# A change to a kernel

A Trainium2 kernel in raw Bass. Each change is traced through the code before it is run; then its result is given, and at the end why.

## The inputs

The reference program's inputs, by name, type and shape:

~~~text
x: float32 [4, 512, 512]
ctx_1024: float32 [4, 512, 256]
L0_xattn_in_proj_w: float32 [512, 256]
L0_xattn_conv_w: float32 [512, 4]
L0_xattn_conv_b: float32 [512]
L0_xattn_x_proj_w: float32 [48, 512]
L0_xattn_dt_proj_w: float32 [512, 16]
L0_xattn_dt_proj_b: float32 [512]
L0_xattn_A_log: float32 [512, 16]
L0_xattn_D: float32 [512]
L0_ffn_wa: float32 [512, 16]
L0_ffn_rg: float32 [16, 512, 256]
L0_ffn_rgb: float32 [16, 256]
L0_ffn_rw1: float32 [16, 512, 256]
L0_ffn_rb1: float32 [16, 256]
L0_ffn_rw2: float32 [16, 256, 512]
L0_ffn_rb2: float32 [16, 512]
L0_ffn_sg: float32 [2, 512, 256]
L0_ffn_sgb: float32 [2, 256]
L0_ffn_sw1: float32 [2, 512, 256]
L0_ffn_sb1: float32 [2, 256]
L0_ffn_sw2: float32 [2, 256, 512]
L0_ffn_sb2: float32 [2, 512]
~~~

## The kernel

This version passes the check below. Parts that the changes do not touch are left out, as marked.

~~~python
from contextlib import ExitStack
import concourse.bass as bass
from concourse import mybir
F32 = mybir.dt.float32
I32 = mybir.dt.int32
U32 = mybir.dt.uint32
ALU = mybir.AluOpType
ACT = mybir.ActivationFunctionType
AX_X = mybir.AxisListType.X
P = 128
BANK = 512
B, L, D = 4, 512, 512
DM, DI, DS, DR, DC = 256, 512, 16, 16, 4
E, SH, F, TOPK = 16, 2, 256, 2
T = B * L
NT = T // P
LT = L // P
EC = DI // P
KC = D // P
MC = DM // P
FC = F // P
STEPS = B * DS
NBLK = (T * TOPK + E * (P - 1)) // P
SLOTS = 3
RING = 4
XD = DR + 2 * DS
EPS = 1e-5
def kernel_body(nc, x, ctx_t, in_proj_t, conv_w, conv_b, x_proj_t, dt_proj_t, dt_b,
                               a_log, d_skip, wa, r_up, r_b1, r_down, r_b2, s_up, s_bg, s_b1,
                               s_down, s_b2, out):
    xn_dram = nc.dram_tensor("xn_scratch", [T + P, D], F32, kind="Internal").ap()
    pair_dram = nc.dram_tensor("pair_of_slot", [NBLK * P, 2], F32, kind="Internal").ap()
    with ExitStack() as ctx:
        def sb(name, shape, dt=F32):
            return ctx.enter_context(nc.sbuf_tensor(name, shape, dt))
        def sem(name):
            return ctx.enter_context(nc.semaphore(name))
        ps = ctx.enter_context(nc.psum_tensor("ps", [P, 8, BANK], F32))
# ... lines 39 to 43 left out
        def view(region, start, *shape):
            n = 1
            for s in shape:
                n *= s
            v = region[:, start:start + n]
            if len(shape) == 2:
                v = v.rearrange("p (a b) -> p a b", b=shape[1])
            if len(shape) == 3:
                v = v.rearrange("p (a b c) -> p a b c", b=shape[1], c=shape[2])
            return v
        ctx_sb = view(rt, 0, MC, T)
        inp_sb = view(rt, MC * T, MC, DI)
        u = view(ru, 0, B, EC * L).rearrange("p b (e l) -> p b e l", l=L)
        delta = view(rd, 0, EC, T)
        du_t = view(rt, 0, NT, DI)
        x_dbl = view(rt, 3 * T, B, L)
        d_u = view(r0, 4096, 2, EC, L)
        no_rows = view(rd, 7680, D)
        conv = view(r0, 8192, 4, L)
        e_abs = view(r0, 0, 2, EC, L)
        one_e = view(r0, 4096, 2, EC, L)
        PROJ_BANK = DT_BANK = (0, 1, 4, 5)
        TURN_BANK = (6, 7, 2, 3)
# ... lines 67 to 69 left out
        MAC = LT - 1
# ... lines 71 to 73 left out
        SIDE_BANK = (4, 5, 6, 7)
# ... lines 75 to 91 left out
        before = sb("before", [P, P])
# ... lines 93 to 100 left out
        bc = sb("bc", [P, NT, XD])
        bcol = sb("bcol", [P, 2, LT])
        wa_sb = sb("wa_sb", [P, KC, E])
        sbg_sb = sb("sbg_sb", [P, SH, FC])
        sb1_sb = sb("sb1_sb", [P, SH, FC])
        sb2_sb = sb("sb2_sb", [P, SH, D])
        stats = sb("stats", [P, 4, 6])
        meanvar = sb("meanvar", [P, 4, 2])
        rstd = sb("rstd", [P, 4])
        shift = sb("shift", [P, 4])
        var_eps = sb("var_eps", [P, 4])
        stats2 = sb("stats2", [P, 4, 6])
        meanvar2 = sb("meanvar2", [P, 4, 2])
        var_eps2 = sb("var_eps2", [P, 4])
        rstd2 = sb("rstd2", [P, 4])
        minus_half = sb("minus_half", [P, 4])
        sg = sb("sg", [P, 2, L])
        prod = sg
        aff = sb("aff", [P, NT, E])
        top = sb("top", [P, NT, 8])
        topi = sb("topi", [P, NT, 8], U32)
        topf = sb("topf", [P, NT, TOPK])
        cnt_blk = sb("cnt_blk", [P, E])
        wsum = sb("wsum", [P, NT])
        pair = sb("pair", [P, TOPK, NT, 2])
        pad_i = sb("pad_i", [NBLK, P], I32)
        iota_i = sb("iota_i", [P, 48], I32)
        iota_f = sb("iota_f", [P, 48])
        tok_i = sb("tok_i", [P, NT], I32)
        tok_f = sb("tok_f", [P, NT])
        hot = sb("hot", [P, TOPK, NT, E])
        member = sb("member", [P, NT, E])
        full = sb("full", [P, E, E])
        nblk = sb("nblk", [P, E])
        blk_end = sb("blk_end", [P, E])
        slot_base = sb("slot_base", [P, E])
        place = sb("place", [P, NT, E])
        picked = sb("picked", [P, TOPK, NT, E])
        slot_f = sb("slot_f", [P, TOPK, NT])
        slot = sb("slot", [P, TOPK, NT], U32)
        blk_cmp = sb("blk_cmp", [P, NBLK, E])
        blk_f = sb("blk_f", [P, NBLK])
        blk_e = sb("blk_e", [P, NBLK], I32)
        blk_new = sb("blk_new", [P, NBLK])
        blk_run = sb("blk_run", [P, NBLK])
        blk_load = sb("blk_load", [P, NBLK], I32)
        blk_slot = sb("blk_slot", [P, NBLK], I32)
        pair_r = sb("pair_r", [NBLK, P, 2])
        ids = sb("ids", [P, NBLK], U32)
        row_w = sb("row_w", [P, NBLK])
        names = """
        waits_passed loaded_first loaded_scan loaded_bias loaded_b2 loaded_shared loaded_sdown id_zero
        ctx_0 ctx_1 ctx_2 ctx_3
        consts_zeroed consts_made dskip_made alog_exp nega_made
        proj_ready conv_first conv_tap conv_done u_ready
        xd_ready xd_copied bc_ready bc_copied dt_ready relu_made abs_made exp_made onep_made lost_made
        ln_made relu_less relu_less_v delta_ready du_made du_last dut_ready dut_copied_a dut_copied_v dsk_ready dsk_copied
        decay_zeroed decay_ready bcol_ready dbut_ready dbu_ready state_ready st_ready mac_done prod_made prod_added
        x_even x_odd ln1_stat ln1_aggr ln1_var ln1_rstd ln1_ready gate_ready gt_ready gated x1_ready
        ln2_stat ln2_aggr ln2_var ln2_rstd xn_ready xnt_ready xnt_copied base_xn base_ready logits_ready
        xn_even_stored xn_odd_stored b2s_made
        aff_ready top_made topi_made topf_made hot_made member_made rank_ready count_ready
        cnt_made full_made nblk_made end_made base_made place_made picked_made slotf_made slots_ready
        wsum_made wrec_made weights_ready
        blkc_made blkf_made blkm_made new_made run_made blocks_ready pair_made ids_stored ids_loaded idst_ready ids_ready
        base_stored pad_stored weights_moved
        sh_ready sg_ready sy_ready so_ready so_added
        up_0 up_1 up_2 up_3 down_0 down_1 down_2 down_3 xg_0 xg_1 xg_2 xg_3 xgt_ready xgt_copied h_ready
        hb_ready hg_ready hy_ready hyt_ready hyt_copied o_ready yb_ready y_ready y_even y_odd
        """.split()
        S = {n: sem(n) for n in names}
        def tile(tensor, t):
            return tensor[:, bass.ds(t, 1)].rearrange("p o n -> p (o n)")
        def since(eng, semaphore, count):
            if not (isinstance(count, int) and count <= 0):
                eng.wait_ge(semaphore, count)
        def wait_apart(eng, semaphore, count):
            eng.wait_ge(semaphore, count)
            eng.sem_inc(S["waits_passed"], 1)
        block = ctx.enter_context(nc.Block())
        ds = bass.ds
        @block.sync
        def _(sp):
            s = S
            sp.dma_start(inp_sb, in_proj_t).then_inc(s["loaded_first"], 16)
            sp.dma_start(convw_sb[:], conv_w).then_inc(s["loaded_first"], 16)
            sp.dma_start(convb_sb[:], conv_b).then_inc(s["loaded_first"], 16)
            for b in range(B):
                sp.dma_start(ctx_sb[:, :, b * L:(b + 1) * L], ctx_t[:, :, b * L:(b + 1) * L]).then_inc(s[f"ctx_{b}"], 16)
            sp.dma_start(xproj_sb[:], x_proj_t).then_inc(s["loaded_scan"], 16)
            sp.dma_start(dtproj_sb[:], dt_proj_t).then_inc(s["loaded_scan"], 16)
            sp.dma_start(dtb_sb[:], dt_b).then_inc(s["loaded_scan"], 16)
            sp.dma_start(dskip_sb[:], d_skip).then_inc(s["loaded_scan"], 16)
            sp.dma_start(nega[:], a_log).then_inc(s["loaded_scan"], 16)
            sp.dma_start(wa_sb[:], wa).then_inc(s["loaded_shared"], 16)
            sp.dma_start(sbg_sb[:], s_bg).then_inc(s["loaded_shared"], 16)
            sp.dma_start(sb1_sb[:], s_b1).then_inc(s["loaded_shared"], 16)
            sp.dma_start(sb2_sb[:], s_b2.unsqueeze(0).to_broadcast([P, SH, D])).then_inc(s["loaded_shared"], 16)
            sp.wait_ge(s["u_ready"], NT)
            sp.dma_start(xb[0], x[0]).then_inc(s["x_even"], 16)
            sp.wait_ge(s["dut_ready"], NT)
            sp.dma_start(sup_sb, s_up).then_inc(s["loaded_shared"], 16)
            sp.wait_ge(s["mac_done"], MAC * STEPS)
            sp.dma_start(xb[1], x[1]).then_inc(s["x_odd"], 16)
            sp.dma_start(sdown_sb, s_down).then_inc(s["loaded_sdown"], 16)
            sp.dma_start(b1_all, r_b1.unsqueeze(0).to_broadcast([P, E, 2 * F])).then_inc(s["loaded_bias"], 16)
            for b in range(B):
                if b + 2 < B:
                    sp.wait_ge(s["x1_ready"], (b + 1) * LT)
                    sp.wait_ge(s["gate_ready"], (b + 1) * EC)
                    sp.dma_start(xb[b % 2], x[b + 2]).then_inc(s["x_odd" if b % 2 else "x_even"], 16)
                for lt in range(LT):
                    t = b * LT + lt
                    sp.wait_ge(s["xn_ready"], t + 1)
                    sp.dma_start(xn_dram[t * P:(t + 1) * P, :], xn[b % 2][:, lt, :]).then_inc(s["xn_odd_stored" if b % 2 else "xn_even_stored"], 16)
            sp.wait_ge(s["blocks_ready"], 2)
            sp.wait_ge(s["base_ready"], NT)
# ... lines 218 to 220 left out
            def load(weights, r_weights, loaded, j, r):
                e = sp.value_load(blk_e[0:1, ds(j, 1)], min_val=0, max_val=E - 1)
                new = sp.value_load(blk_load[0:1, ds(j, 1)], min_val=0, max_val=1)
                slot_j = sp.value_load(blk_slot[0:1, ds(j, 1)], min_val=0, max_val=SLOTS - 1)
                sp.dma_start(weights[:, ds(slot_j, 1)], r_weights[ds(e, 1)], cond=new).then_inc(s[f"{loaded}_{r}"], 16)
            def load_up(j, r):
                if not isinstance(j, int) or j >= SLOTS:
                    wait_apart(sp, s["h_ready"], j - SLOTS + 1)
                load(up_w, r_up, "up", j, r)
            def load_down(j, r):
                if not isinstance(j, int) or j >= SLOTS:
                    wait_apart(sp, s["o_ready"], j - SLOTS + 1)
                load(down_w, r_down, "down", j, r)
# ... lines 234 to 248 left out
                for r in range(RING):
                    load_up(RING * jj + r + 2, (r + 2) % RING)
                    load_down(RING * jj + r, r)
            for j in range((NBLK - 2) // RING * RING, NBLK):
                if j + 2 < NBLK:
                    load_up(j + 2, (j + 2) % RING)
                load_down(j, j % RING)
        @block.gpsimd
        def _(pool):
            s = S
            pool.memset(ident[:], 0.0).then_inc(s["consts_zeroed"], 1)
            pool.memset(ones[:], 1.0).then_inc(s["consts_zeroed"], 1)
            pool.memset(pair_r[:], 0.0).then_inc(s["consts_zeroed"], 1)
            pool.memset(no_rows, 0.0).then_inc(s["consts_zeroed"], 1)
            pool.iota(pad_i[:], [[1, P]], base=T, channel_multiplier=0).then_inc(s["consts_zeroed"], 1)
            pool.memset(minus_half[:], -0.5).then_inc(s["consts_zeroed"], 1)
            pool.wait_ge(s["consts_zeroed"], 6)
            pool.affine_select(out=ident[:], in_=ident[:], compare_op=ALU.not_equal, fill=1.0, base=0,
                               pattern=[[-1, P]], channel_multiplier=1).then_inc(s["consts_made"], 1)
            pool.affine_select(out=before[:], in_=ones[:], compare_op=ALU.is_gt, fill=0.0, base=0,
                               pattern=[[1, P]], channel_multiplier=-1).then_inc(s["consts_made"], 1)
            pool.iota(iota_i[:], [[1, 48]], base=0, channel_multiplier=0).then_inc(s["consts_made"], 1)
            pool.iota(tok_i[:], [[P, NT]], base=0, channel_multiplier=1).then_inc(s["consts_made"], 1)
            pool.tensor_copy(pair_r[:, :, 0], pad_i[:]).then_inc(s["consts_made"], 1)
            pool.wait_ge(s["consts_made"], 5)
            pool.dma_start(xn_dram[T:T + P, :], no_rows).then_inc(s["pad_stored"], 16)
            pool.dma_start(out[T:T + P, :], no_rows).then_inc(s["pad_stored"], 16)
            pool.dma_start(pair_dram.rearrange("(j p) o -> j (p o)", p=P),
                           pair_r[:].rearrange("j p o -> j (p o)")).then_inc(s["id_zero"], 16)
            pool.tensor_copy(iota_f[:], iota_i[:]).then_inc(s["consts_made"], 1)
            pool.tensor_copy(tok_f[:], tok_i[:]).then_inc(s["consts_made"], 1)
            pool.wait_ge(s["loaded_scan"], 16 * 5)
            for b in range(B):
                pool.wait_ge(s["u_ready"], EC * (b + 1))
                since(pool, s["dsk_ready"], LT * (b - 1))
                for ec in range(EC):
                    pool.tensor_scalar(d_u[:, b % 2, ec], u[:, b, ec], dskip_sb[:, ec:ec + 1], 1.0,
                                       ALU.mult, ALU.mult).then_inc(s["dskip_made"], 1)
            def less_lost(b):
                pool.wait_ge(s["lost_made"], b + 1)
                pool.wait_ge(s["relu_made"], EC * (b + 1))
                d = delta[:, :, b * L:(b + 1) * L]
                pool.tensor_tensor(d, d, e_abs[:, b % 2], ALU.subtract).then_inc(s["relu_less"], 1)
            def delta_u(b):
                pool.wait_ge(s["delta_ready"], b + 1)
                pool.wait_ge(s["xd_ready"], b + 1)
                pool.wait_ge(s["dskip_made"], EC * (b + 1))
                pool.tensor_tensor(u[:, b], delta[:, :, b * L:(b + 1) * L], u[:, b], ALU.mult).then_inc(s["du_made"], 1)
            def rstd_first(b):
                pool.wait_ge(s["ln1_var"], b + 1)
                since(pool, s["gate_ready"], EC * b)
                pool.tensor_tensor(rstd[:], var_eps[:], minus_half[:], ALU.pow).then_inc(s["ln1_rstd"], 1)
            less_lost(0)
            rstd_first(0)
            less_lost(1)
            delta_u(0)
            delta_u(1)
            delta_u(2)
            pool.wait_ge(s["dut_copied_a"], NT // 4)
            pool.wait_ge(s["dut_copied_v"], NT // 4)
            pool.wait_ge(s["bc_copied"], B)
            def turned_products(b, n, half):
                k = b * DS + n
                since(pool, s["dbu_ready"], EC * (k - 1))
                pool.tensor_copy(bcol[:, half], bc[:, b * LT:(b + 1) * LT, ds(n + DR, 1)].rearrange(
                    "p t o -> p (t o)")).then_inc(s["bcol_ready"], 1)
                wait_apart(pool, s["bcol_ready"], k + 1)
                for lt in range(LT):
                    pool.tensor_scalar(dbu_t[:, half, lt], du_t[:, b * LT + lt], bcol[:, half, lt:lt + 1],
                                       1.0, ALU.mult, ALU.mult).then_inc(s["dbut_ready"], 1)
            def add_product(b, n, half):
                k = b * DS + n
                wait_apart(pool, s["prod_made"], k + 1)
                since(pool, s["prod_added"], k)
                pool.tensor_tensor(acc[:, b * LT + MAC], acc[:, b * LT + MAC], prod[:, half], ALU.add).then_inc(s["prod_added"], 1)
            LAG = 3
            for b in range(B):
                if b == 1:
                    pool.wait_ge(s["dut_copied_a"], NT // 2)
                    pool.wait_ge(s["dut_copied_v"], NT // 2)
                for n in range(4):
                    turned_products(b, n, n % 2)
                    k = b * DS + n - LAG
                    if k >= 0:
                        add_product(k // DS, k % DS, k % 2)
                with pool.Fori(2, DS // 2) as nn:
                    for half in range(2):
                        turned_products(b, 2 * nn + half, half)
                        add_product(b, 2 * nn + half - LAG, 1 - half)
            for n in range(DS - LAG, DS):
                add_product(B - 1, n, n % 2)
            pool.wait_ge(s["loaded_shared"], 16 * 5)
            pool.tensor_tensor(sb2_sb[:, 0], sb2_sb[:, 0], sb2_sb[:, 1], ALU.add).then_inc(s["b2s_made"], 1)
            pool.wait_ge(s["b2s_made"], 1)
            def rstd_second(b):
                pool.wait_ge(s["ln2_var"], b + 1)
                pool.tensor_tensor(rstd2[:], var_eps2[:], minus_half[:], ALU.pow).then_inc(s["ln2_rstd"], 1)
            def base(b):
                for lt in range(LT):
                    t = b * LT + lt
                    pool.wait_ge(s["xn_ready"], t + 1)
                    pool.tensor_tensor(acc[:, t], acc[:, t], xn[b % 2][:, lt], ALU.add).then_inc(s["base_xn"], 1)
                    pool.wait_ge(s["base_xn"], t + 1)
                    pool.tensor_tensor(acc[:, t], acc[:, t], sb2_sb[:, 0], ALU.add).then_inc(s["base_ready"], 1)
            rstd_second(0)
            for b in range(1, B):
                rstd_first(b)
                base(b - 1)
                rstd_second(b)
            base(B - 1)
            pool.wait_ge(s["slots_ready"], 1)
            pool.wait_ge(s["pair_made"], 1)
            pool.wait_ge(s["weights_ready"], TOPK)
            pool.wait_ge(s["id_zero"], 16)
# ... lines 363 to 371 left out
            def fetch(j):
                pool.indirect_dma_start(out=xg[:, j % RING], out_offset=None, in_=xn_dram,
                                        in_offset=bass.IndirectOffsetOnAxis(ids[:, j:j + 1], 0)).then_inc(
                                            s[f"xg_{j % RING}"], 16)
# ... lines 376 to 382 left out
            BEHIND = 4
            for i in range(NBLK + BEHIND):
# ... lines 385 to 391 left out
                if j > 0:
                    pool.wait_ge(s["y_even" if j % 2 else "y_odd"], 16 * ((j + 1) // 2))
                pool.indirect_dma_start(out=out, out_offset=bass.IndirectOffsetOnAxis(ids[:, j:j + 1], 0),
                                        in_=y_sb[:, j % 2], in_offset=None, compute_op=ALU.add).then_inc(
                                            s["y_odd" if j % 2 else "y_even"], 16)
            pool.wait_ge(s["y_even"], 16 * ((NBLK + 1) // 2))
            pool.wait_ge(s["y_odd"], 16 * (NBLK // 2))
        @block.scalar
        def _(act):
# ... lines 401 to 407 left out
            def last_tap(i):
                act.wait_ge(s["proj_ready"], i + 1)
                since(act, s["u_ready"], i - 3)
                act.activation(conv[:, i % 4], ps[:, PROJ_BANK[i % 4]], ACT.Identity, bias=convb_sb[:, i % EC:i % EC + 1],
                               scale=convw_sb[:, i % EC, DC - 1:DC]).then_inc(s["conv_first"], 1)
            def silu(i):
                b, ec = i // EC, i % EC
                act.wait_ge(s["conv_done"], i + 1)
                act.activation(u[:, b, ec], conv[:, i % 4], ACT.Silu).then_inc(s["u_ready"], 1)
            def copy_x_dbl(b):
                act.wait_ge(s["xd_ready"], b + 1)
                act.copy(x_dbl[0:XD, b], ps[0:XD, 2]).then_inc(s["xd_copied"], 1)
            def copy_bc(b):
                act.wait_ge(s["bc_ready"], b + 1)
                act.copy(bc[:, b * LT:(b + 1) * LT].rearrange("p t c -> p (t c)"),
                         ps[:, 3, 0:LT * XD]).then_inc(s["bc_copied"], 1)
            def copy_d_u(t):
                act.wait_ge(s["dsk_ready"], t + 1)
                act.copy(acc[:, t], ps[:, 6 + t % 2]).then_inc(s["dsk_copied"], 1)
            def copies(b, part):
                if part == 1:
                    copy_x_dbl(b)
                    copy_d_u(LT * b)
                if part == 2:
                    copy_d_u(LT * b + 1)
                    copy_bc(b)
                if part == 3:
                    copy_d_u(LT * b + 2)
                    copy_d_u(LT * b + 3)
# ... lines 437 to 444 left out
            def exponential(b):
                since(act, s["relu_less"], b - 1)
                for ec in range(EC):
                    act.wait_ge(s["dt_ready"], b * EC + ec + 1)
                    act.activation(e_abs[:, b % 2, ec], ps[:, DT_BANK[ec]], ACT.Abs,
                                   bias=dtb_sb[:, ec:ec + 1]).then_inc(s["abs_made"], 1)
                act.wait_ge(s["abs_made"], EC * (b + 1))
                act.activation(e_abs[:, b % 2], e_abs[:, b % 2], ACT.Exp, scale=-1.0).then_inc(s["exp_made"], 1)
            def logarithm(b):
                act.wait_ge(s["lost_made"], b + 1)
                act.activation(one_e[:, b % 2], one_e[:, b % 2], ACT.Ln).then_inc(s["ln_made"], 1)
            def copy_du(b):
                for lt in range(0, LT, 2):
                    t = b * LT + lt
                    act.wait_ge(s["dut_ready"], t + 1)
                    act.copy(du_t[:, t], ps[:, TURN_BANK[lt]]).then_inc(s["dut_copied_a"], 1)
            exponential(0)
            exponential(1)
# ... lines 463 to 474 left out
            act.wait_ge(s["nega_made"], 1)
            act.wait_ge(s["delta_ready"], B)
            def decays(k, half):
                for ec in range(EC):
                    since(act, s["state_ready"], EC * (k - 2) + ec + 1)
                    act.activation(decay[:, half, ec, 1:L], delta[:, ec, ds((k // DS) * L + 1, L - 1)], ACT.Exp,
                                   scale=nega[:, ec, ds(k % DS, 1)]).then_inc(s["decay_ready"], 1)
            def product(k, half):
                t = (k // DS) * LT + MAC
                since(act, s["prod_added"], k - 1)
                act.wait_ge(s["st_ready"], LT * (k + 1))
                act.activation(prod[:, half], ps[:, 4 + MAC], ACT.Copy,
                               scale=tile(bc, t)[:, ds(k % DS + DR + DS, 1)]).then_inc(s["prod_made"], 1)
# ... lines 488 to 497 left out
            def gates(b):
                act.wait_ge(s["ln1_ready"], b + 1)
                since(act, s["gt_ready"], LT * b)
                for ec in range(EC):
                    act.activation(gate[:, ec], xb[b % 2][:, ec], ACT.Silu, bias=shift[:, ec:ec + 1],
                                   scale=rstd[:, ec:ec + 1]).then_inc(s["gate_ready"], 1)
            def turn_normed(b):
                for lt in range(LT):
                    t = b * LT + lt
                    act.wait_ge(s["xnt_ready"], t + 1)
                    act.copy(xn_t[:, :, t * P:(t + 1) * P], ps[:, SIDE_BANK[lt]].rearrange(
                        "p (k n) -> p k n", n=P)).then_inc(s["xnt_copied"], 1)
            def gelu(i):
                q = i % (SH * FC)
                act.wait_ge(s["sh_ready"], i + 1)
                since(act, s["sy_ready"], i - 1)
                act.activation(sg[:, i % 2], ps[:, 2 * (i % 2)], ACT.Gelu,
                               bias=sbg_sb[:, q // FC, q % FC:q % FC + 1]).then_inc(s["sg_ready"], 1)
# ... lines 516 to 540 left out
            def turn_tokens(j, half):
                act.wait_ge(s["xgt_ready"], j + 1)
                since(act, s["h_ready"], j - 1)
                act.copy(xg_t[:, half], ps[:, 4]).then_inc(s["xgt_copied"], 1)
            def hidden_gate(j, half):
                act.wait_ge(s["hb_ready"], j + 1)
                act.activation(hg[:, half], hb[:, half, 0:F], ACT.Gelu).then_inc(s["hg_ready"], 1)
            def turn_hidden(j, half):
                act.wait_ge(s["hyt_ready"], j + 1)
                act.copy(hy_t[:, half], ps[:, 2 + half, 0:F]).then_inc(s["hyt_copied"], 1)
            def block_result(j, half, pair):
                act.wait_ge(s["yb_ready"], j + 1)
                if not (isinstance(pair, int) and pair <= 0):
                    wait_apart(act, s["y_odd" if half else "y_even"], 16 * pair)
                act.activation(y_sb[:, half], yb[:, half], ACT.Copy, scale=row_w[:, ds(j, 1)]).then_inc(s["y_ready"], 1)
            turn_tokens(0, 0)
            turn_tokens(1, 1)
            hidden_gate(0, 0)
            turn_hidden(0, 0)
            turn_tokens(2, 0)
            hidden_gate(1, 1)
            turn_hidden(1, 1)
            turn_tokens(3, 1)
            for j in (2, 3):
                hidden_gate(j, j % 2)
                turn_hidden(j, j % 2)
                turn_tokens(j + 2, j % 2)
                block_result(j - 2, j % 2, 0)
            with act.Fori(2, (NBLK - 3) // 2) as jj:
                for half in range(2):
                    j = 2 * jj + half
                    hidden_gate(j, half)
                    turn_hidden(j, half)
                    turn_tokens(j + 2, half)
                    block_result(j - 2, half, jj - 1)
            for j in range(NBLK - 3, NBLK):
                hidden_gate(j, j % 2)
                turn_hidden(j, j % 2)
                if j + 2 < NBLK:
                    turn_tokens(j + 2, j % 2)
                block_result(j - 2, j % 2, (j - 2) // 2)
            for j in range(NBLK - 2, NBLK):
                block_result(j, j % 2, j // 2)
        @block.vector
        def _(dve):
            s = S
            for i in range(NT):
                dve.wait_ge(s["conv_first"], i + 1)
                c, ec = conv[:, i % 4], i % EC
                for back in range(1, DC):
                    if back > 1:
                        dve.wait_ge(s["conv_tap"], (DC - 2) * i + back - 1)
                    dve.scalar_tensor_tensor(
                        out=c[:, back:L], in0=ps[:, PROJ_BANK[i % 4], 0:L - back],
                        scalar=convw_sb[:, ec, DC - 1 - back:DC - back], in1=c[:, back:L],
                        op0=ALU.mult, op1=ALU.add).then_inc(s["conv_done" if back == DC - 1 else "conv_tap"], 1)
            def one_and_lost(b):
                e_b, one_b = e_abs[:, b % 2], one_e[:, b % 2]
                dve.wait_ge(s["exp_made"], b + 1)
                if b < 2:
                    dve.wait_ge(s["dsk_ready"], LT * (B - 2 + b + 1))
                else:
                    dve.wait_ge(s["delta_ready"], b - 1)
                dve.tensor_scalar(one_b, e_b, 1.0, None, ALU.add).then_inc(s["onep_made"], 1)
                dve.wait_ge(s["onep_made"], b + 1)
                dve.scalar_tensor_tensor(out=e_b, in0=one_b, scalar=-1.0, in1=e_b, op0=ALU.add,
                                         op1=ALU.subtract).then_inc(s["lost_made"], 1)
            def relu(b):
                for ec in range(EC):
                    dve.wait_ge(s["abs_made"], b * EC + ec + 1)
                    dve.tensor_scalar(delta[:, ec, b * L:(b + 1) * L], ps[:, DT_BANK[ec]], dtb_sb[:, ec:ec + 1], 0.0,
                                      ALU.add, ALU.max).then_inc(s["relu_made"], 1)
            def less_lost(b):
                d = delta[:, :, b * L:(b + 1) * L]
                dve.wait_ge(s["lost_made"], b + 1)
                dve.wait_ge(s["relu_made"], EC * (b + 1))
                dve.tensor_tensor(d, d, e_abs[:, b % 2], ALU.subtract).then_inc(s["relu_less_v"], 1)
            def add_logarithm(b):
                d = delta[:, :, b * L:(b + 1) * L]
                dve.wait_ge(s["ln_made"], b + 1)
                if b < 2:
                    dve.wait_ge(s["relu_less"], b + 1)
                else:
                    dve.wait_ge(s["relu_less_v"], b - 1)
                dve.tensor_tensor(d, one_e[:, b % 2], d, ALU.add).then_inc(s["delta_ready"], 1)
            def first_norm(b):
                dve.wait_ge(s["x_odd" if b % 2 else "x_even"], 16 * (b // 2 + 1))
                for ec in range(EC):
                    dve.bn_stats(stats[:, ec], xb[b % 2][:, ec]).then_inc(s["ln1_stat"], 1)
                dve.wait_ge(s["ln1_stat"], EC * (b + 1))
                for ec in range(EC):
                    dve.bn_aggr(meanvar[:, ec], stats[:, ec]).then_inc(s["ln1_aggr"], 1)
                dve.wait_ge(s["ln1_aggr"], EC * (b + 1))
                since(dve, s["gate_ready"], EC * b)
                dve.tensor_scalar(var_eps[:], meanvar[:, :, 1], EPS, None, ALU.add).then_inc(s["ln1_var"], 1)
                dve.wait_ge(s["ln1_rstd"], b + 1)
                dve.scalar_tensor_tensor(out=shift[:], in0=meanvar[:, :, 0], scalar=-1.0, in1=rstd[:],
                                         op0=ALU.mult, op1=ALU.mult).then_inc(s["ln1_ready"], 1)
            def copy_du(b):
                for lt in range(1, LT, 2):
                    t = b * LT + lt
                    dve.wait_ge(s["dut_ready"], t + 1)
                    dve.tensor_copy(du_t[:, t], ps[:, TURN_BANK[lt]]).then_inc(s["dut_copied_v"], 1)
            dve.wait_ge(s["loaded_scan"], 16 * 5)
            dve.wait_ge(s["pad_stored"], 16 * 2)
            relu(0)
            one_and_lost(0)
            relu(1)
            first_norm(0)
            one_and_lost(1)
            relu(2)
            add_logarithm(0)
            one_and_lost(2)
            less_lost(2)
            relu(3)
            add_logarithm(1)
            one_and_lost(3)
            less_lost(3)
            add_logarithm(2)
            copy_du(0)
            add_logarithm(3)
            dve.wait_ge(s["delta_ready"], B)
            dve.tensor_tensor(u[:, B - 1], delta[:, :, (B - 1) * L:T], u[:, B - 1], ALU.mult).then_inc(s["du_last"], 1)
            copy_du(1)
            copy_du(2)
            copy_du(3)
            dve.wait_ge(s["bc_copied"], B)
            dve.wait_ge(s["dsk_copied"], NT)
            def scans(k, half):
                since(dve, s["st_ready"], LT * (k - 1))
                for ec in range(0, EC, 2):
                    dve.wait_ge(s["decay_ready"], EC * k + ec + 2)
                    dve.wait_ge(s["dbu_ready"], EC * k + ec + 2)
                    dve.tensor_tensor_scan(state[:, half, ec:ec + 2].rearrange("p e l -> p (e l)"),
                                           decay[:, half, ec:ec + 2].rearrange("p e l -> p (e l)"),
                                           ps[:, ec:ec + 2].rearrange("p e l -> p (e l)"), 0.0, ALU.mult,
                                           ALU.add).then_inc(s["state_ready"], 2)
            def sums(k):
                since(dve, s["mac_done"], MAC * k)
                for lt in range(MAC):
                    t = (k // DS) * LT + lt
                    dve.wait_ge(s["st_ready"], LT * k + lt + 1)
                    dve.scalar_tensor_tensor(
                        out=tile(acc, t), in0=ps[:, 4 + lt], scalar=tile(bc, t)[:, ds(k % DS + DR + DS, 1)],
                        in1=tile(acc, t), op0=ALU.mult, op1=ALU.add).then_inc(s["mac_done"], 1)
            for half in range(2):
                dve.memset(decay[:, half, :, 0:1], 0.0).then_inc(s["decay_zeroed"], 1)
            dve.wait_ge(s["decay_zeroed"], 2)
            scans(0, 0)
            scans(1, 1)
            sums(0)
            with dve.Fori(1, STEPS // 2) as kk:
                for half in range(2):
                    scans(2 * kk + half, half)
                    sums(2 * kk + half - 1)
            sums(STEPS - 1)
            def gate_and_add(b, tiles):
                for lt in tiles:
                    t = b * LT + lt
                    dve.wait_ge(s["gt_ready"], t + 1)
                    dve.tensor_tensor(acc[:, t], ps[:, SIDE_BANK[lt]], acc[:, t], ALU.mult).then_inc(s["gated"], 1)
                    dve.wait_ge(s["gated"], t + 1)
                    dve.tensor_tensor(acc[:, t], acc[:, t], xb[b % 2][:, lt], ALU.add).then_inc(s["x1_ready"], 1)
                    dve.wait_ge(s["x1_ready"], t + 1)
                    dve.bn_stats(stats2[:, lt], acc[:, t]).then_inc(s["ln2_stat"], 1)
                    dve.wait_ge(s["ln2_stat"], t + 1)
                    dve.bn_aggr(meanvar2[:, lt], stats2[:, lt]).then_inc(s["ln2_aggr"], 1)
            def normed(b):
                dve.wait_ge(s["ln2_aggr"], LT * (b + 1))
                dve.tensor_scalar(var_eps2[:], meanvar2[:, :, 1], EPS, None, ALU.add).then_inc(s["ln2_var"], 1)
                dve.wait_ge(s["ln2_rstd"], b + 1)
                if b >= 2:
                    dve.wait_ge(s["xn_odd_stored" if b % 2 else "xn_even_stored"], 16 * LT * (b // 2))
                    dve.wait_ge(s["xnt_ready"], LT * (b - 1))
                    dve.wait_ge(s["base_xn"], LT * (b - 1))
                for lt in range(LT):
                    dve.tensor_scalar(xn[b % 2][:, lt], acc[:, b * LT + lt], meanvar2[:, lt, 0:1], rstd2[:, lt:lt + 1],
                                      ALU.subtract, ALU.mult).then_inc(s["xn_ready"], 1)
            def hidden_shared(i):
                q = i % (SH * FC)
                dve.wait_ge(s["sg_ready"], i + 1)
                since(dve, s["so_ready"], LT * (i // (SH * FC)))
                dve.scalar_tensor_tensor(out=sy_t[:, q], in0=ps[:, 2 * (i % 2) + 1],
                                         scalar=sb1_sb[:, q // FC, q % FC:q % FC + 1], in1=sg[:, i % 2],
                                         op0=ALU.add, op1=ALU.mult).then_inc(s["sy_ready"], 1)
            def add_shared(b):
                for lt in range(LT):
                    t = b * LT + lt
                    dve.wait_ge(s["so_ready"], t + 1)
                    dve.wait_ge(s["base_ready"], t + 1)
                    dve.tensor_tensor(acc[:, t], ps[:, 6 + lt % 2], acc[:, t], ALU.add).then_inc(s["so_added"], 1)
# ... lines 732 to 748 left out
            def weigh_pairs():
                dve.tensor_tensor(wsum[:], top[:, :, 0], top[:, :, 1], ALU.add).then_inc(s["wsum_made"], 1)
                dve.wait_ge(s["wsum_made"], 1)
                dve.reciprocal(wsum[:], wsum[:]).then_inc(s["wrec_made"], 1)
                dve.wait_ge(s["wrec_made"], 1)
                dve.tensor_copy(pair[:, :, :, 0], tok_f[:].unsqueeze(1).to_broadcast([P, TOPK, NT])).then_inc(s["pair_made"], 1)
                for k in range(TOPK):
                    dve.tensor_tensor(pair[:, k, :, 1], top[:, :, k], wsum[:], ALU.mult).then_inc(s["weights_ready"], 1)
            def place_pairs():
                dve.wait_ge(s["count_ready"], 1)
                dve.tensor_scalar(cnt_blk[:], ps[:, SIDE_BANK[0], 0:E], 1.0 / P, None, ALU.mult).then_inc(s["cnt_made"], 1)
                dve.wait_ge(s["cnt_made"], 1)
                dve.tensor_tensor(full[:], cnt_blk[:].unsqueeze(2).to_broadcast([P, E, E]),
# ... lines 762 to 764 left out
                dve.wait_ge(s["nblk_made"], 1)
                dve.tensor_tensor_scan(blk_end[:], ones[:, 0:E], nblk[:], 0.0, ALU.mult, ALU.add).then_inc(s["end_made"], 1)
                dve.wait_ge(s["end_made"], 1)
                dve.tensor_tensor(slot_base[:], blk_end[:], nblk[:], ALU.subtract).then_inc(s["base_made"], 1)
                dve.wait_ge(s["base_made"], 1)
                dve.wait_ge(s["rank_ready"], 1)
                dve.scalar_tensor_tensor(out=place[:], in0=slot_base[:].unsqueeze(1).to_broadcast([P, NT, E]),
                                         scalar=float(P), in1=ps[:, SIDE_BANK[1], 0:NT * E].rearrange("p (t e) -> p t e", e=E),
                                         op0=ALU.mult, op1=ALU.add).then_inc(s["place_made"], 1)
                dve.wait_ge(s["place_made"], 1)
                for k in range(TOPK):
                    dve.tensor_tensor(picked[:, k], hot[:, k], place[:], ALU.mult).then_inc(s["picked_made"], 1)
                dve.wait_ge(s["picked_made"], TOPK)
                dve.tensor_reduce(slot_f[:], picked[:], AX_X, ALU.add).then_inc(s["slotf_made"], 1)
# ... lines 779 to 790 left out
                dve.tensor_copy(blk_load[:], blk_new[:]).then_inc(s["blocks_ready"], 1)
                dve.tensor_tensor_scan(blk_run[:], ones[:, 0:NBLK], blk_new[:], -1.0, ALU.mult, ALU.add).then_inc(s["run_made"], 1)
                dve.wait_ge(s["run_made"], 1)
                rounds = (E - 1) // SLOTS
# ... lines 795 to 800 left out
                dve.scalar_tensor_tensor(out=blk_slot[:], in0=blk_f[:], scalar=-float(SLOTS), in1=blk_run[:],
                                         op0=ALU.mult, op1=ALU.add).then_inc(s["blocks_ready"], 1)
            every, early, late = range(LT), range(LT // 2), range(LT // 2, LT)
            dve.wait_ge(s["prod_added"], STEPS)
# ... lines 805 to 846 left out
            def hidden(j, half):
                e = dve.value_load(blk_e[0:1, ds(j, 1)], min_val=0, max_val=E - 1)
                dve.wait_ge(s["h_ready"], j + 1)
                dve.tensor_tensor(hb[:, half], ps[:, half], tile(b1_all, e), ALU.add).then_inc(s["hb_ready"], 1)
                since(dve, s["hyt_ready"], j - 1)
                dve.wait_ge(s["hg_ready"], j + 1)
                dve.wait_ge(s["hb_ready"], j + 1)
                dve.tensor_tensor(hy[:, half], hg[:, half], hb[:, half, F:2 * F], ALU.mult).then_inc(s["hy_ready"], 1)
            def add_bias(j, half):
                e = dve.value_load(blk_e[0:1, ds(j, 1)], min_val=0, max_val=E - 1)
                since(dve, s["y_ready"], j - 1)
                dve.wait_ge(s["o_ready"], j + 1)
                dve.tensor_tensor(yb[:, half], ps[:, 6 + half], tile(b2_all, e), ALU.add).then_inc(s["yb_ready"], 1)
            hidden(0, 0)
            hidden(1, 1)
            dve.wait_ge(s["loaded_b2"], 16 * 2)
            for j in (2, 3):
                hidden(j, j % 2)
                add_bias(j - 2, j % 2)
            with dve.Fori(2, NBLK // 2) as jj:
                for half in range(2):
                    hidden(2 * jj + half, half)
                    add_bias(2 * jj + half - 2, half)
            hidden(NBLK - 1, (NBLK - 1) % 2)
            for j in range(NBLK - 3, NBLK):
                add_bias(j, j % 2)
        @block.tensor
        def _(pe):
            s = S
            def project_in(b):
                pe.wait_ge(s[f"ctx_{b}"], 16)
                for ec in range(EC):
                    i = b * EC + ec
                    since(pe, s["conv_done"], i - 3)
                    for mc in range(MC):
                        mm = pe.matmul(ps[:, PROJ_BANK[i % 4]], inp_sb[:, mc, ec * P:(ec + 1) * P],
                                       ctx_sb[:, mc, b * L:(b + 1) * L], start=(mc == 0), stop=(mc == MC - 1))
                    mm.then_inc(s["proj_ready"], 1)
            def project_x(b):
                pe.wait_ge(s["u_ready"], EC * (b + 1))
                since(pe, s["xd_copied"], b)
                for ec in range(EC):
                    mm = pe.matmul(ps[0:XD, 2], xproj_sb[:, ec, :], u[:, b, ec],
                                   start=(ec == 0), stop=(ec == EC - 1))
                mm.then_inc(s["xd_ready"], 1)
                for lt in range(LT):
                    t = b * LT + lt
                    pe.wait_ge(s["dskip_made"], EC * (b + 1))
                    since(pe, s["dsk_copied"], t - 1)
                    for ec in range(EC):
                        mm = pe.transpose(ps[:, 6 + t % 2, ec * P:(ec + 1) * P], d_u[:, b % 2, ec, lt * P:(lt + 1) * P], ident[:])
                    mm.then_inc(s["dsk_ready"], 1)
                    if lt == 1:
                        pe.wait_ge(s["xd_copied"], b + 1)
                        since(pe, s["bc_copied"], b)
                        for i in range(LT):
                            mm = pe.transpose(ps[:, 3, i * XD:(i + 1) * XD], x_dbl[0:XD, b, i * P:(i + 1) * P], ident[0:XD, 0:XD])
                        mm.then_inc(s["bc_ready"], 1)
            def project_dt(b):
                pe.wait_ge(s["xd_copied"], b + 1)
                for ec in range(EC):
                    since(pe, s["relu_made"], EC * (b - 1) + ec + 1)
                    pe.matmul(ps[:, DT_BANK[ec]], dtproj_sb[:, ec * P:(ec + 1) * P], x_dbl[0:DR, b],
                              start=True, stop=True).then_inc(s["dt_ready"], 1)
            def turn_du(b):
                if b < B - 1:
                    pe.wait_ge(s["du_made"], b + 1)
                else:
                    pe.wait_ge(s["du_last"], 1)
                if b == 0:
                    pe.wait_ge(s["dsk_copied"], NT)
                    pe.wait_ge(s["bc_copied"], B)
                for lt in range(LT):
                    t = b * LT + lt
                    since(pe, s["dut_copied_v" if lt % 2 else "dut_copied_a"], 2 * (b - 1) + lt // 2 + 1)
                    for ec in range(EC):
                        mm = pe.transpose(ps[:, TURN_BANK[lt], ec * P:(ec + 1) * P], u[:, b, ec, lt * P:(lt + 1) * P], ident[:])
                    mm.then_inc(s["dut_ready"], 1)
            pe.wait_ge(s["loaded_first"], 16 * 3)
            project_in(0)
            pe.wait_ge(s["loaded_scan"], 16 * 5)
            pe.wait_ge(s["consts_made"], 2)
            for b in range(1, B):
                project_in(b)
                project_x(b - 1)
            pe.wait_ge(s["conv_done"], NT)
            project_dt(0)
            project_dt(1)
            project_x(B - 1)
            project_dt(2)
            project_dt(3)
            turn_du(0)
            turn_du(1)
            turn_du(2)
            turn_du(3)
            pe.wait_ge(s["dut_copied_a"], NT // 2)
            pe.wait_ge(s["dut_copied_v"], NT // 2)
            def products(k, half):
                pe.wait_ge(s["dbut_ready"], LT * (k + 1))
                for ec in range(EC):
                    since(pe, s["state_ready"], EC * (k - 1) + ec + 1)
                    for lt in range(LT):
                        mm = pe.transpose(ps[:, ec, lt * P:(lt + 1) * P], dbu_t[:, half, lt, ec * P:(ec + 1) * P], ident[:])
                    mm.then_inc(s["dbu_ready"], 1)
            def states(k, half):
                pe.wait_ge(s["state_ready"], EC * (k + 1))
                for lt in range(LT):
                    if lt < MAC:
                        since(pe, s["mac_done"], MAC * (k - 1) + lt + 1)
                    else:
                        since(pe, s["prod_made"], k)
                    for ec in range(EC):
                        mm = pe.transpose(ps[:, 4 + lt, ec * P:(ec + 1) * P], state[:, half, ec, lt * P:(lt + 1) * P], ident[:])
                    mm.then_inc(s["st_ready"], 1)
            products(0, 0)
            products(1, 1)
            states(0, 0)
            with pe.Fori(1, STEPS // 2) as kk:
                for half in range(2):
                    products(2 * kk + half, half)
                    states(2 * kk + half - 1, 1 - half)
            states(STEPS - 1, 1)
            def turn_gates(b):
                pe.wait_ge(s["gate_ready"], EC * (b + 1))
                since(pe, s["xnt_copied"], LT * b)
                if b == 2:
                    pe.wait_ge(s["so_added"], LT)
                for lt in range(LT):
                    for ec in range(EC):
                        mm = pe.transpose(ps[:, SIDE_BANK[lt], ec * P:(ec + 1) * P], gate[:, ec, lt * P:(lt + 1) * P], ident[:])
                    mm.then_inc(s["gt_ready"], 1)
            def turn_normed(b):
                for lt in range(LT):
                    pe.wait_ge(s["xn_ready"], b * LT + lt + 1)
                    for kc in range(KC):
                        mm = pe.transpose(ps[:, SIDE_BANK[lt], kc * P:(kc + 1) * P], xn[b % 2][:, lt, kc * P:(kc + 1) * P], ident[:])
                    mm.then_inc(s["xnt_ready"], 1)
            def logits(b):
                pe.wait_ge(s["xnt_copied"], LT * (b + 1))
                for t in range(b * LT, (b + 1) * LT):
                    for kc in range(KC):
                        mm = pe.matmul(ps[:, SIDE_BANK[0], t * E:(t + 1) * E], xn_t[:, kc, t * P:(t + 1) * P], wa_sb[:, kc, :],
                                       start=(kc == 0), stop=(kc == KC - 1))
                    mm.then_inc(s["logits_ready"], 1)
            def up_shared(i):
                b, q = i // (SH * FC), i % (SH * FC)
                e, fc = q // FC, q % FC
                pe.wait_ge(s["xnt_copied"], LT * (b + 1))
                since(pe, s["sy_ready"], i - 1)
                for part in range(2):
                    col = part * F + fc * P
                    for kc in range(KC):
                        mm = pe.matmul(ps[:, 2 * (i % 2) + part], sup_sb[:, e, kc, col:col + P], xn_t[:, kc, b * L:(b + 1) * L],
                                       start=(kc == 0), stop=(kc == KC - 1))
                mm.then_inc(s["sh_ready"], 1)
# ... lines 1002 to 1015 left out
            def count_and_rank():
                pe.wait_ge(s["member_made"], 1)
                for t in range(NT):
                    mm = pe.matmul(ps[:, SIDE_BANK[0], 0:E], ones[:], member[:, t], start=(t == 0), stop=(t == NT - 1))
                mm.then_inc(s["count_ready"], 1)
                pe.matmul(ps[:, SIDE_BANK[1], 0:NT * E], before[:], member[:].rearrange("p t e -> p (t e)"), start=True, stop=False)
                for t in range(NT - 1):
                    mm = pe.matmul(ps[:, SIDE_BANK[1], (t + 1) * E:NT * E], ones[:],
                                   member[:, t:t + 1].to_broadcast([P, NT - 1 - t, E]), start=False, stop=(t == NT - 2))
                mm.then_inc(s["rank_ready"], 1)
# ... lines 1026 to 1066 left out
            def turn_tokens(j, r, round_):
                pe.wait_ge(s[f"xg_{r}"], 16 * (round_ + 1))
                since(pe, s["xgt_copied"], j)
                for kc in range(KC):
                    mm = pe.transpose(ps[:, 4, kc * P:(kc + 1) * P], xg[:, r, kc * P:(kc + 1) * P], ident[:])
                mm.then_inc(s["xgt_ready"], 1)
            def up(j, r, round_):
                slot_j = pe.value_load(blk_slot[0:1, ds(j, 1)], min_val=0, max_val=SLOTS - 1)
                pe.wait_ge(s["xgt_copied"], j + 1)
                pe.wait_ge(s[f"up_{r}"], 16 * (round_ + 1))
                since(pe, s["hb_ready"], j - 1)
                for kc in range(KC):
                    mm = pe.matmul(ps[:, r % 2], xg_t[:, r % 2, kc * P:(kc + 1) * P],
                                   up_w[:, ds(slot_j, 1), kc, :].rearrange("p o f -> p (o f)"),
                                   start=(kc == 0), stop=(kc == KC - 1))
                mm.then_inc(s["h_ready"], 1)
            def turn_hidden(j, r):
                pe.wait_ge(s["hy_ready"], j + 1)
                since(pe, s["hyt_copied"], j - 1)
                for fc in range(FC):
                    mm = pe.transpose(ps[:, 2 + r % 2, fc * P:(fc + 1) * P], hy[:, r % 2, fc * P:(fc + 1) * P], ident[:])
                mm.then_inc(s["hyt_ready"], 1)
            def down(j, r, round_):
                slot_j = pe.value_load(blk_slot[0:1, ds(j, 1)], min_val=0, max_val=SLOTS - 1)
                pe.wait_ge(s["hyt_copied"], j + 1)
                pe.wait_ge(s[f"down_{r}"], 16 * (round_ + 1))
                since(pe, s["yb_ready"], j - 1)
                for fc in range(FC):
                    mm = pe.matmul(ps[:, 6 + r % 2], hy_t[:, r % 2, fc * P:(fc + 1) * P],
                                   down_w[:, ds(slot_j, 1), fc, :].rearrange("p o d -> p (o d)"),
                                   start=(fc == 0), stop=(fc == FC - 1))
                mm.then_inc(s["o_ready"], 1)
            def step(j, round_, r):
                up(j + 1, (r + 1) % RING, round_ + (r + 1) // RING)
                turn_hidden(j, r)
                turn_tokens(j + 2, (r + 2) % RING, round_ + (r + 2) // RING)
                down(j - 1, (r - 1) % RING, round_ + (r - 1) // RING)
# ... lines 1104 to 1122 left out
def _columns(v, n):
    return v.reshape(n, P).T
def _rows(w, n):
    import numpy as np
    w = w.reshape(*w.shape[:-2], n, P, w.shape[-1])
    return np.swapaxes(w, -3, -2)
def kernel(**inputs):
# ... lines 1130 to 1157 left out
    for name, a in laid.items():
        a = np.ascontiguousarray(a)
        arrays[f"in_{name}"] = a
        args.append(nc.dram_tensor(f"in_{name}", a.shape, mybir.dt.from_np(a.dtype), kind="ExternalInput").ap())
    out = nc.dram_tensor("out", [T + P, D], F32, kind="ExternalOutput").ap()
# ... lines 1163 to 1166 left out
~~~

## The check

Each version is built for the chip and then run in the instruction-level simulator with its race detector on. The run must end, and the outputs must be finite and agree with the reference within bounds. A version can fail by a data race, a semaphore race, a deadlock, NaN or inf, wrong values, a read of memory that it has not written, or a refusal by the build. The simulator fills memory that was never written with NaN and refuses most reads of bytes that still belong to an earlier tile.

## Change 1, to the kernel above

~~~diff
--- before.py
+++ after.py
@@ -154,7 +154,7 @@
         consts_zeroed consts_made dskip_made alog_exp nega_made
         proj_ready conv_first conv_tap conv_done u_ready
         xd_ready xd_copied bc_ready bc_copied dt_ready relu_made abs_made exp_made onep_made lost_made
-        ln_made relu_less relu_less_v delta_ready du_made du_last dut_ready dut_copied_a dut_copied_v dsk_ready dsk_copied
+        ln_made relu_less delta_ready du_made du_last dut_ready dut_copied_a dut_copied_v dsk_ready dsk_copied
         decay_zeroed decay_ready bcol_ready dbut_ready dbu_ready state_ready st_ready mac_done prod_made prod_added
         x_even x_odd ln1_stat ln1_aggr ln1_var ln1_rstd ln1_ready gate_ready gt_ready gated x1_ready
         ln2_stat ln2_aggr ln2_var ln2_rstd xn_ready xnt_ready xnt_copied base_xn base_ready logits_ready
@@ -302,8 +302,9 @@
             rstd_first(0)
             less_lost(1)
             delta_u(0)
+            less_lost(2)
+            less_lost(3)
             delta_u(1)
-            delta_u(2)
             pool.wait_ge(s["dut_copied_a"], NT // 4)
             pool.wait_ge(s["dut_copied_v"], NT // 4)
             pool.wait_ge(s["bc_copied"], B)
@@ -610,19 +611,16 @@
                     dve.wait_ge(s["abs_made"], b * EC + ec + 1)
                     dve.tensor_scalar(delta[:, ec, b * L:(b + 1) * L], ps[:, DT_BANK[ec]], dtb_sb[:, ec:ec + 1], 0.0,
                                       ALU.add, ALU.max).then_inc(s["relu_made"], 1)
-            def less_lost(b):
-                d = delta[:, :, b * L:(b + 1) * L]
-                dve.wait_ge(s["lost_made"], b + 1)
-                dve.wait_ge(s["relu_made"], EC * (b + 1))
-                dve.tensor_tensor(d, d, e_abs[:, b % 2], ALU.subtract).then_inc(s["relu_less_v"], 1)
             def add_logarithm(b):
                 d = delta[:, :, b * L:(b + 1) * L]
                 dve.wait_ge(s["ln_made"], b + 1)
-                if b < 2:
-                    dve.wait_ge(s["relu_less"], b + 1)
-                else:
-                    dve.wait_ge(s["relu_less_v"], b - 1)
+                dve.wait_ge(s["relu_less"], b + 1)
                 dve.tensor_tensor(d, one_e[:, b % 2], d, ALU.add).then_inc(s["delta_ready"], 1)
+            def delta_u(b):
+                dve.wait_ge(s["delta_ready"], b + 1)
+                dve.wait_ge(s["xd_ready"], b + 1)
+                dve.wait_ge(s["dskip_made"], EC * (b + 1))
+                dve.tensor_tensor(u[:, b], delta[:, :, b * L:(b + 1) * L], u[:, b], ALU.mult).then_inc(s["du_last"], 1)
             def first_norm(b):
                 dve.wait_ge(s["x_odd" if b % 2 else "x_even"], 16 * (b // 2 + 1))
                 for ec in range(EC):
@@ -651,16 +649,14 @@
             relu(2)
             add_logarithm(0)
             one_and_lost(2)
-            less_lost(2)
             relu(3)
+            one_and_lost(3)
             add_logarithm(1)
-            one_and_lost(3)
-            less_lost(3)
             add_logarithm(2)
             copy_du(0)
+            delta_u(2)
             add_logarithm(3)
-            dve.wait_ge(s["delta_ready"], B)
-            dve.tensor_tensor(u[:, B - 1], delta[:, :, (B - 1) * L:T], u[:, B - 1], ALU.mult).then_inc(s["du_last"], 1)
+            delta_u(3)
             copy_du(1)
             copy_du(2)
             copy_du(3)
@@ -909,10 +905,10 @@
                     pe.matmul(ps[:, DT_BANK[ec]], dtproj_sb[:, ec * P:(ec + 1) * P], x_dbl[0:DR, b],
                               start=True, stop=True).then_inc(s["dt_ready"], 1)
             def turn_du(b):
-                if b < B - 1:
+                if b < 2:
                     pe.wait_ge(s["du_made"], b + 1)
                 else:
-                    pe.wait_ge(s["du_last"], 1)
+                    pe.wait_ge(s["du_last"], b - 1)
                 if b == 0:
                     pe.wait_ge(s["dsk_copied"], NT)
                     pe.wait_ge(s["bc_copied"], B)
~~~

### Trace

1. The hunks, in order.
 - Names: `relu_less_v` is dropped from the semaphore list.
 - Pool sequence: `less_lost(2)` and `less_lost(3)` are added after `delta_u(0)`, and `delta_u(2)` is removed. Touches `delta`, `e_abs`, `u`, `relu_less`, `du_made`.
 - DVE helpers: `less_lost` is removed, `add_logarithm` waits on `relu_less` for all b, and a new `delta_u` increments `du_last`.
 - DVE sequence: `one_and_lost(3)` moves ahead of `add_logarithm(1)`, both `less_lost` calls go, and `delta_u(2)` and `delta_u(3)` are placed around `add_logarithm(3)`.
 - PE `turn_du`: b < 2 waits on `du_made`, and b = 2, 3 wait on `du_last` >= 1, 2.

2. Does any printed line still use `relu_less_v`? Its increment was in the DVE `less_lost` and its wait in `add_logarithm`, and both are gone. ACT's `exponential` uses `relu_less`. No printed user is left.

3. Pool `less_lost(2)`. It runs `pool.wait_ge(s["lost_made"], b + 1)` with 3 and `relu_made` >= 12, then subtracts `e_abs[:, 0]` from `delta` columns 1024 to 1535. The operands are SBUF fp32, which GPSIMD may use. The writer of `delta` block 2 is DVE `relu(2)`, whose four increments bring `relu_made` to 12. The writer of `e_abs[:, 0]` is `one_and_lost(2)`, which raises `lost_made` to 3. Both writers are ordered before the read.

4. Can ACT overwrite `e_abs` too early? `exponential(2)` waits for `relu_less` >= 1 and `exponential(3)` for >= 2. `less_lost(0)` read half 0 and `less_lost(1)` read half 1. Pool still issues both before `delta_u(0)`, so these waits keep their meaning. No exponential follows b = 3.

5. `add_logarithm(b)` now needs `relu_less` >= b + 1. For b = 0, 1 this matches the earlier waits. For b = 2 it needs 3, from Pool's `less_lost(2)`. For b = 3 it needs 4, from `less_lost(3)`. Only Pool increments `relu_less`, in the order 0, 1, 2, 3, so the count identifies the block.

6. The DVE queue after the change, from the scan part on: `relu(0)`, `one_and_lost(0)`, `relu(1)`, `first_norm(0)`, `one_and_lost(1)`, `relu(2)`, `add_logarithm(0)`, `one_and_lost(2)`, `relu(3)`, `one_and_lost(3)`, `add_logarithm(1)`, `add_logarithm(2)`, `copy_du(0)`, `delta_u(2)`, `add_logarithm(3)`, `delta_u(3)`. Which waits does each `one_and_lost` hold? The helper is untouched:
 `if b < 2: dve.wait_ge(s["dsk_ready"], LT * (B - 2 + b + 1))`
 `else: dve.wait_ge(s["delta_ready"], b - 1)`
 For b = 0 it needs `dsk_ready` >= 12, and for b = 1 it needs 16. For b = 2 it needs `delta_ready` >= 1, and for b = 3 it needs `delta_ready` >= 2. The last two guard reuse of `one_e` halves 0 and 1, which `add_logarithm(b - 2)` reads.

7. `delta_ready` is counted by hand. Its only printed increment is in `add_logarithm`: `dve.tensor_tensor(d, one_e[:, b % 2], d, ALU.add).then_inc(s["delta_ready"], 1)`. After `add_logarithm(0)` the count is 1. `one_and_lost(2)` needs 1, so it passes. `relu(3)` follows. Then `one_and_lost(3)` needs 2 while the count is 1. The second increment belongs to `add_logarithm(1)`, which now stands behind this wait in the same DVE program. In the old order `add_logarithm(1)` preceded `one_and_lost(3)`, giving exactly 2.

8. Could an unseen line supply the missing increment? Left-out ACT lines sit between `exponential(1)` and the `nega_made` wait. ACT then waits `act.wait_ge(s["delta_ready"], B)` with B = 4, and the four `add_logarithm` calls give exactly 4. A fifth increment elsewhere would loosen every `delta_ready` wait in the passing kernel, such as the Pool and DVE ones guarding `delta`. The printed lines give four sources and four counts, so the missing increment is in `add_logarithm(1)`.

9. Is the point really reached, and is anything raced beforehand? `relu(3)` needs `abs_made` 13 to 16 from `exponential(3)`. That needs `relu_less` >= 2, which comes from Pool's `less_lost(1)`. That in turn needs `lost_made` >= 2 and, ahead of it, `rstd_first(0)`, which `first_norm(0)` feeds through `ln1_var`. All of these precede the blocked wait. `project_dt(3)` needs `relu_made` 9 to 12 from `relu(2)`, also ahead. So DVE arrives at `one_and_lost(3)`, passes `exp_made` >= 4, and stops at `delta_ready` >= 2.

10. What the other engines do then. Pool passes `delta_u(0)` (`delta_ready` >= 1) and `less_lost(2)`, then waits in `less_lost(3)` for `lost_made` >= 4. That increment comes from `one_and_lost(3)`, which is blocked. Pool's `delta_u(1)` sits behind it and would need `delta_ready` >= 2 anyway. PE may do `turn_du(0)`, then waits for `du_made` >= 2. ACT cannot reach `delta_ready` >= 4. SP waits for `dut_ready` >= 16. Every engine ends on something downstream of the DVE wait.

11. Remaining places, briefly. The new DVE `delta_u(2)` waits for `delta_ready` >= 3, which `add_logarithm(2)` would supply, since it stands ahead in the queue. It also waits for `xd_ready` >= 3 and `dskip_made` >= 12, which cover PE's and Pool's reads of `u`. `delta_u(3)` needs 4, 4 and 16. `turn_du(2)` and `turn_du(3)` wait for `du_last` >= 1 and >= 2, matching DVE's order. `copy_du(0)` ahead of `delta_u(2)` needs only `dut_ready` up to 4 from `turn_du(0)`, which depends on `du_made` >= 1. These edges are consistent but are not reached.

12. Does an earlier fault outrank the stall? Up to the block, the only new work executed is Pool `less_lost(2)`, whose reads and writes are ordered as in step 3. It works on `delta` block 2, while `delta_u(0)` used block 0. The two share no bytes. No new PSUM access, operand kind or allocation appears. Space is unchanged apart from one semaphore fewer.

13. Weighing. The self-wait in `one_and_lost(3)` does not depend on timing: DVE waits for `delta_ready` = 2 before the instruction that makes it 2. It is met on every schedule, and no race or bad read is found ahead of it. The forecast is a deadlock, with Pool also held in `less_lost(3)`.

Verdict before the run: it deadlocks (chance of passing: 2 in 100).

### Result

The version deadlocked.

~~~text
DeadlockException: Deadlock detected!
simulate(): machine quiescent with 14 timeline(s) still parked — deadlock:
  Core 0: DVE waits for an instruction of its own.
  The program has branches, so an instruction said to be still to come may never run.
  Core 0: DVE is stuck at I-3199 (TensorScalarPtr, kernel.py:605): delta_ready (Sem134) is 1 and must be >= 2. DVE I-3204 (TensorTensor, kernel.py:618) would add 1, but comes 3 instructions after this wait, on the same engine; 2 more instructions would add to it.
  Core 0: ACT is st
~~~

## Trying a fix

Step 7 found this fault. I-3199 in `one_and_lost(3)` waits for `delta_ready` >= 2 while it is 1; I-3204, `add_logarithm(1)`, would add the second, three instructions later on DVE. The message is cut at ACT. The repair must put that increment ahead of the wait.

~~~diff
--- before.py
+++ after.py
@@ -651,6 +651,6 @@
             one_and_lost(2)
             relu(3)
+            add_logarithm(1)
             one_and_lost(3)
-            add_logarithm(1)
             add_logarithm(2)
             copy_du(0)
~~~

`add_logarithm(1)` needs `ln_made` and `relu_less` at 2, neither of which depends on `one_and_lost(3)`. It raises `delta_ready` to 2, so the guard on `one_e` half 1 is kept and can be met. `less_lost(3)` on Pool then gets `lost_made` at 4, before `delta_u(1)`. The risk lies in edges first reached now: `du_last` at 1 and 2 and the left-out ACT order. The printed waits cover them, which outweighs that risk. Chance of passing: 91 in 100.

The patched version passed the check.

The run confirms that the new order ends and agrees with the reference; the patched version was not run on a chip. It cures the fault with the guard on `one_e` half 1 kept, and gives up only the earlier place of `one_and_lost(3)`. The moved `less_lost` and `delta_u` calls stay. The forecast's independence of `ln_made` and "The printed waits cover them" guessed at left-out ACT lines, where `logarithm` is called.

## Why change 1 failed

The rule that decides the case is that a wait cannot be met by a later instruction of the engine that waits. It rests on the DVE program and on the Trainium skill's page "TensorE: Matmul & The Clock Gate", which calls the DVE queue strict FIFO. Before the change, `add_logarithm(1)` stood ahead of `one_and_lost(3)` and protected these lines. A chip would hang as well (not run).

The trace in hindsight. The verdict of a deadlock was right. Step 7 decided it, with step 6 supplying the unchanged wait and the new call order. Step 8 argued about left-out lines; the message settles it, since I-3204 and two more instructions are all that would still add, for a total of 4. Step 9's claim that DVE reaches the wait is confirmed by the message. Step 10's places for Pool, PE and SP fit the code, but the printed part of the message does not show them. Step 11's new edges are supported by the patched version, which keeps them and passes.

To carry over. When calls are reordered within one engine's program, list each semaphore that this same engine both raises and waits on, and recount its value at every moved wait. A buffer-reuse guard such as `delta_ready` >= b - 1 fixes how far the producer may run ahead of its reader.
